# A change to a kernel

A Trainium2 kernel in raw Bass. Each change is traced through the code before it is run; then its result is given, and at the end why.

## The kernel

This version passes the check below. Parts that the changes do not touch are left out, as marked.

~~~python
import math
import concourse.bass as bass
from concourse import mybir
from contextlib import ExitStack
P = 128
F32 = mybir.dt.float32
BF16 = mybir.dt.bfloat16
I32 = mybir.dt.int32
ALU = mybir.AluOpType
ACT = mybir.ActivationFunctionType
AX = mybir.AxisListType
def gnn_ffn_program(nc, x, src, dst, edge_type, rel_w, h_bias, loop_w, wr, br, w1, b1, w2, b2, out):
    N, D = x.shape
    E = src.shape[0]
    R = rel_w.shape[0]
    H = w1.shape[1]
    KC = D // P
    HC = H // P
    NB = -(-N // P)
    LAST = N - (NB - 1) * P
    CH = 7
    NCH = NB // CH
    ACT_TILES = 4
    J = 3
    EP = 128
    GE = J * EP
    WHOLE_PAIR = J * P
    PAIRS_FULL = E // WHOLE_PAIR
    SLOTS = 8
    RING = 16
    STAGES = 2
    TURNS = (2, 3)
    LAG = 2
    AHEAD = 7
    NG_FULL = E // GE
    NG = -(-E // GE)
    NGT = -(-NG // 8) * 8
    LOAD = 8
    CONSTS = 7
    GT = 5
    ROW = GT * P
    W = P // R
    KR = KC * R
    OPEN = P + W
    WAIT_CLEAR = 3
    LOOP, LOOP_TAKE, CLOSE, CLEAR, RELATION, ENTER, DEVIATE, NORM = -1, 0, 1, 2, 2, 4, 5, 6
    TURN, TURN_TAKE, UP, GELU, DOWN, LEAVE = 7, 8, 9, 10, 12, 13
    TICKS = NG + LAG + LEAVE
    def closing_group(b):
        share = (b + 1) * P / N
        if share >= 1:
            return NG - 1
        spread = 5 * math.sqrt(E * share * (1 - share))
        return min(NG - 1, math.ceil((share * E + spread) / GE) - 1)
# ... lines 55 to 58 left out
    DVE_DIGITS = 10
    SELECTED = max(1, int(0.5 * N)) - 1
    SCALE = 0.7071067811865476
    EPS = 1e-5
    FFN_STEPS = 7
    BANK = 512
    assert NB == NCH * CH and NCH % 2 == 1 and NGT <= GT * P and W * R == P
    ctx = ExitStack()
    with ctx:
        def sb(name, shape, dt=F32):
            return ctx.enter_context(nc.sbuf_tensor(name, shape, dt))
        def sem(name):
            return ctx.enter_context(nc.semaphore(name))
        table = nc.dram_tensor("normed_table", [NB * P, D], F32).ap()
        table_chunks = table.rearrange("(c p v) d -> c p v d", p=P, v=CH)
        residual = nc.dram_tensor("residual", [NB * P, D], F32).ap()
        residual_chunks = residual.rearrange("(c v p) d -> c p v d", p=P, v=CH)
        acc = sb("acc", [P, NB, D])
# ... lines 77 to 85 left out
        hidden = sb("hidden", [P, HC, P])
        flat = acc[:, :, :].rearrange("p b d -> p (b d)")
        def edge_area(k):
            return flat[:, k * GT * GE:(k + 1) * GT * GE]
        src_s, type_s, dst_s = (edge_area(k).bitcast(I32).rearrange("p (t e) -> p t e", t=GT) for k in range(3))
        src_f, key_s = (edge_area(k).rearrange("p (t e) -> p t e", t=GT) for k in (3, 4))
        def row_area(k, dt=F32):
            a = flat[0:1, k * ROW:(k + 1) * ROW]
            return a if dt is F32 else a.bitcast(dt)
        gmin_i, block_i = row_area(0, I32), row_area(1, I32)
        offset_i, parity_i = row_area(2, I32), row_area(3, I32)
        block_f, below, beyond = row_area(4), row_area(5), row_area(6)
        lowest_block, highest_block = (flat[0:1, 5 * GT * GE + k * ROW:5 * GT * GE + k * ROW + NG] for k in range(2))
        ring_rows = messages[:, :, :].rearrange("p s (v d) -> p (s v) d", d=D)
        closed_rows = closed[:, :, :].rearrange("p k n -> p (k n)").rearrange("p (v d) -> p v d", d=D)
        chunk_rows = [ring_rows[:, c * CH:(c + 1) * CH, :] for c in range(NCH - 1)] + [closed_rows[:, 0:CH, :]]
        loop_sb = sb("loop_sb", [P, KC, D])
        normed_x = sb("normed_x", [P, D])
        normed_x_t = sb("normed_x_t", [P, KC, P])
        x_block = sb("x_block", [P, D])
        resid = sb("resid", [P, D])
        position = sb("position", [1, NGT], I32)
        stage = sb("stage", [P, STAGES, D])
        flag_i = sb("flag_i", [1, 1], I32)
        regular = sb("regular", [P, 1])
        bad = sb("bad", [P, 1])
        violations = sb("violations", [1, 1])
        normed = sb("normed", [P, D])
        normed_t = sb("normed_t", [P, KC, P])
        x1 = sb("x1", [P, D])
        stats = sb("stats", [P, 6])
        moments = sb("moments", [P, 2])
        deviation = sb("deviation", [P, 1])
# ... lines 119 to 121 left out
        one = sb("one", [P, 1])
        ident = sb("ident", [P, P])
        iota0 = sb("iota0", [P, P])
        part = sb("part", [P, 1])
        bias_b = sb("bias_b", [P, D])
        b2_b = sb("b2_b", [P, D])
        wr_b = sb("wr_b", [P, D])
# ... lines 129 to 132 left out
        one_rows = one[:, 0:1].broadcast_to([P, P])
        def areas(of):
            at = [0]
            def take(n, dt=F32):
                a = of[:, at[0]:at[0] + n]
                at[0] += n
                return a if dt is F32 else a.bitcast(dt)
            return take
# ... lines 141 to 151 left out
        routing = sb("routing", [P, 15 * NB + P + 5 * 15 + 7 + 9 * NB + NB + 1])
        rt = areas(routing)
        compared = rt(15 * NB).rearrange("p (d b) -> p d b", d=15)
        before = rt(P)
        pick_counts, digits, candidates, reached, enough = (rt(15) for _ in range(5))
        above_count, floor_, passed, quota, real, pad_key, minus = (rt(1) for _ in range(7))
        tied, above, key_hi, key_lo, zeros, keep = (rt(NB) for _ in range(6))
        key_i, sign_i, half_i = (rt(NB, I32) for _ in range(3))
        tie_base = rt(NB + 1)
        banks = [ctx.enter_context(nc.psum_tensor(f"bank{i}", [P, BANK], F32)) for i in range(8)]
        columns = banks[7][:, 0:P]
        pads_set = sem("pads_set")
        node_pad_set = sem("node_pad_set")
        consts = sem("consts")
        src_in = sem("src_in")
        edges_in = sem("edges_in")
        x_in = [sem(f"x_in{c}") for c in range(NCH - 1)]
        x_last_in = sem("x_last_in")
        loop_in = sem("loop_in")
        rel_in = sem("rel_in")
        small_in = sem("small_in")
        ffn_w_in = sem("ffn_w_in")
        norm_step = sem("norm_step")
        norm_deviation = sem("norm_deviation")
        norm_scaled = sem("norm_scaled")
        norm_ready = sem("norm_ready")
        norm_pool_ready = sem("norm_pool_ready")
        stored = sem("stored")
        acc_ready = sem("acc_ready")
        x_block_in = sem("x_block_in")
        resid_ready = sem("resid_ready")
        resid_stored = sem("resid_stored")
        bounds_set = sem("bounds_set")
        resid_in = [sem(f"resid_in{c}") for c in range(NCH)]
        normed_x_in = sem("normed_x_in")
        loop_turned = sem("loop_turned")
        loop_t_ready = sem("loop_t_ready")
        src_f_ready = sem("src_f_ready")
        index_step = sem("index_step")
        keys_flat = sem("keys_flat")
        slab_turned = sem("slab_turned")
        slab_taken = sem("slab_taken")
# ... lines 194 to 196 left out
        row_step = sem("row_step")
        tables_ready = sem("tables_ready")
        sums_clear = sem("sums_clear")
        columns_ready = sem("columns_ready")
        gathered = [sem(f"gathered{i}") for i in range(RING)]
        onehot_ready = sem("onehot_ready")
        summed = sem("summed")
# ... lines 204 to 210 left out
        agg_taken = sem("agg_taken")
# ... lines 212 to 248 left out
        def _(sp):
# ... lines 250 to 255 left out
            def store(c):
                sp.wait_ge(norm_ready, c + 1)
                sp.wait_ge(norm_pool_ready, c + 1)
                sp.dma_start(table_chunks[c], chunk_rows[c]).then_inc(stored, 16)
            for c in range(NCH):
                store(c)
            for to, a in ((bias_b, h_bias), (b2_b, b2)):
                sp.dma_start(to[:, :], a.rearrange("(o d) -> o d", o=1).broadcast_to([P, D])).then_inc(small_in, 16)
            sp.dma_start(wr_b[:, :], wr.rearrange("d o -> o d").broadcast_to([P, D])).then_inc(small_in, 16)
            sp.dma_start(br_b[:, :], br.rearrange("(o d) -> o d", o=1).broadcast_to([P, 1])).then_inc(small_in, 16)
            sp.dma_start(b1_col[:, :], b1.rearrange("(m p) -> p m", p=P),
                         allow_slow_non_contiguous=True).then_inc(small_in, 16)
            for k in range(KC):
                sp.dma_start(rel_sb[:, k, :].rearrange("p (r o) -> p r o", r=R),
                             rel_w[:, k * P:(k + 1) * P, :].rearrange("r p o -> p r o")).then_inc(rel_in, 16)
            sp.dma_start(w1_sb[:, :, :], w1.rearrange("(k p) h -> p k h", p=P)).then_inc(ffn_w_in, 16)
            sp.dma_start(w2_sb[:, :, :], w2.rearrange("(m p) d -> p m d", p=P)).then_inc(ffn_w_in, 16)
            table_blocks = table.rearrange("(b p) d -> b p d", p=P)
            residual_blocks = residual.rearrange("(b p) d -> b p d", p=P)
            x_blocks = x[0:(NB - 1) * P, :].rearrange("(b p) d -> b p d", p=P)
            sp.wait_ge(stored, 16 * NCH)
            sp.dma_start(normed_x[:, :], table_blocks[0]).then_inc(normed_x_in, 16)
            sp.dma_start(x_block[:, :], x_blocks[0]).then_inc(x_block_in, 16)
            def keep_residual(b):
                sp.wait_ge(resid_ready, b + 1)
                sp.dma_start(residual_blocks[b], resid[:, :]).then_inc(resid_stored, 16)
            for b in range(1, NB):
                sp.wait_ge(loop_turned, b)
                sp.dma_start(normed_x[:, :], table_blocks[b]).then_inc(normed_x_in, 16)
                sp.wait_ge(agg_taken, b + 1)
                if b < NB - 1:
                    sp.dma_start(x_block[:, :], x_blocks[b]).then_inc(x_block_in, 16)
                else:
                    sp.dma_start(x_block[0:LAST, :], x[(NB - 1) * P:N, :]).then_inc(x_block_in, 16)
                keep_residual(b - 1)
            keep_residual(NB - 1)
            sp.wait_ge(summed, NG)
            sp.wait_ge(agg_ready, NB + 1)
            sp.wait_ge(resid_stored, 16 * NB)
            for c in range(NCH):
                sp.dma_start(chunk_rows[c], residual_chunks[c]).then_inc(resid_in[c], 16)
            for q in range(NB // 4):
                sp.wait_ge(output_ready, 4 * q + 4)
                sp.dma_start(out[4 * q * P:4 * (q + 1) * P, :].rearrange("(b p) d -> p b d", p=P),
                             acc[:, 4 * q:4 * q + 4, :]).then_inc(written, 16)
            sp.wait_ge(output_ready, NB)
            sp.dma_start(out[(NB - 1) * P:N, :], acc[0:LAST, NB - 1, :]).then_inc(written, 16)
            sp.wait_ge(written, 16 * (NB // 4 + 1))
        @block.gpsimd
        def _(pool):
            nc.gpsimd.memset(src_s[:, GT - 1, :], 0).then_inc(pads_set, 1)
            pool.wait_ge(pads_set, 1)
            nc.gpsimd.memset(closed_rows[P - 32:P, 0:CH, :], 0.0).then_inc(node_pad_set, 1)
            x_chunks = x[0:last_first * P, :].rearrange("(c p v) d -> c p v d", p=P, v=CH)
            for c in range(NCH - 1):
# ... lines 311 to 313 left out
                           x[last_first * P:last_first * P + last_whole * CH, :].rearrange("(p v) d -> p v d", v=CH)).then_inc(x_last_in, 16)
            pool.dma_start(closed_rows[last_whole:last_whole + 1, 0:last_rest, :],
                           x[N - last_rest:N, :].rearrange("(p v) d -> p v d", p=1)).then_inc(x_last_in, 16)
            nc.gpsimd.memset(dst_s[:, GT - 1, :], -1).then_inc(pads_set, 1)
            nc.gpsimd.memset(type_s[:, GT - 1, :], 0).then_inc(pads_set, 1)
            pool.wait_ge(pads_set, 3)
            for a, to in ((dst, dst_s), (edge_type, type_s)):
                pool.dma_start(to[:, 0:full_tiles, :], a[0:full_tiles * P * GE].rearrange("(t p e) -> p t e", p=P, e=GE)).then_inc(edges_in, 16)
                pool.dma_start(to[0:rest, full_tiles, :], a[full_tiles * P * GE:NG_FULL * GE].rearrange("(p e) -> p e", e=GE)).then_inc(edges_in, 16)
                pool.dma_start(to[rest:rest + 1, full_tiles, 0:E - NG_FULL * GE],
                               a[NG_FULL * GE:E].rearrange("(p e) -> p e", p=1)).then_inc(edges_in, 16)
            nc.gpsimd.memset(ident[:, :], 0.0).then_inc(node_pad_set, 1)
            nc.gpsimd.memset(eps[:, :], EPS).then_inc(consts, 1)
            nc.gpsimd.memset(zero[:, :], 0.0).then_inc(consts, 1)
            nc.gpsimd.memset(one[:, :], 1.0).then_inc(consts, 1)
            nc.gpsimd.iota(iota0[:, :], [[1, P]], base=0, channel_multiplier=0,
                           allow_small_or_imprecise_dtypes=True).then_inc(consts, 1)
            nc.gpsimd.iota(part[:, :], [[0, 1]], base=0, channel_multiplier=1,
                           allow_small_or_imprecise_dtypes=True).then_inc(consts, 1)
            nc.gpsimd.iota(block_first[:, :], [[P, NB]], base=0, channel_multiplier=0,
                           allow_small_or_imprecise_dtypes=True).then_inc(consts, 1)
            pool.wait_ge(node_pad_set, 2)
            nc.gpsimd.affine_select(out=ident[:, :], in_=ident[:, :], compare_op=ALU.not_equal, fill=1.0,
                                    base=0, pattern=[[-1, P]], channel_multiplier=1).then_inc(consts, 1)
            pool.wait_ge(src_in, 16 * 3)
            nc.gpsimd.tensor_copy(src_f, src_s).then_inc(src_f_ready, 1)
            for c in range(NCH):
                pool.wait_ge(norm_scaled, 2 * c + 2)
                pool.sem_inc(pool_carrier, 1)
                for v in range(ACT_TILES, CH):
                    last = nc.gpsimd.tensor_scalar(chunk_rows[c][:, v, :], chunk_rows[c][:, v, :], chunk_rstd[:, c, v:v + 1],
                                                   chunk_shift[:, c, v:v + 1], ALU.mult, ALU.add)
                last.then_inc(norm_pool_ready, 1)
            nc.gpsimd.memset(sums[:, :, :], 0.0).then_inc(sums_clear, 1)
            pool.wait_ge(src_f_ready, 1)
            for k, of, lag in ((0, lowest_block, 0), (1, highest_block, WAIT_CLEAR)):
                for b in range(NB + 1):
                    first = closes[b - 1] + 1 + lag if b else 0
                    last = min(closes[b] + 1 + lag if b < NB else NG, NG)
                    if first < last:
                        nc.gpsimd.memset(of[:, first:last], float(b + k)).then_inc(bounds_set, 1)
            last_row = pool.to_reg(NB * P - 1)
            def gather(g):
                if g >= RING:
                    pool.wait_ge(summed, g - RING + 1)
                for j in range(J):
                    pool.indirect_dma_start(messages[0:EP, g % RING, j * D:(j + 1) * D], None, table,
                                            bass.IndirectOffsetOnAxis(ap=gather_rows[0:EP, g, j:j + 1], axis=0)).then_inc(gathered[g % RING], 16)
            pool.wait_ge(stored, 16 * NCH)
            pool.wait_ge(slab_taken, GT)
            pool.sem_inc(pool_carrier, 1)
            for g in range(RING):
                gather(g)
            pool.wait_ge(tables_ready, 1)
            flag = pool.value_load(flag_i[0:1, 0:1], min_val=0, max_val=1)
            def general_load(g, whole):
                for to, a in ((edge_src, src), (edge_type_i, edge_type), (edge_dst, dst)):
                    for first, n, parts in (((0, J, P),) if whole else ((0, (E - g * WHOLE_PAIR) // P, P),
                                                                       ((E - g * WHOLE_PAIR) // P, 1, (E - g * WHOLE_PAIR) % P))):
                        if n == 0 or parts == 0:
                            continue
                        piece = a[0:PAIRS_FULL * WHOLE_PAIR].rearrange("(g j p) -> g p j", p=P, j=J)[g] if whole else \
                            a[g * WHOLE_PAIR + first * P:g * WHOLE_PAIR + first * P + n * parts].rearrange("(j p) -> p j", p=parts)
                        pool.dma_start(to[0:parts, first:first + n], piece,
                                       allow_slow_non_contiguous=True).then_inc(general_in, 16)
            def general_gather():
                for j in range(J):
                    pool.indirect_dma_start(general_rows_sb[:, j * D:(j + 1) * D], None, table,
                                            bass.IndirectOffsetOnAxis(ap=edge_src[:, j:j + 1], axis=0),
                                            bounds_check=last_row).then_inc(general_rows, 16)
            with pool.If(flag > 0):
# ... lines 385 to 392 left out
                pool.wait_ge(general_added, PAIRS_FULL * NB + 1)
                nc.gpsimd.memset(edge_src[:, :], 0).then_inc(general_pads, 1)
                nc.gpsimd.memset(edge_type_i[:, :], 0).then_inc(general_pads, 1)
                nc.gpsimd.memset(edge_dst[:, :], -1).then_inc(general_pads, 1)
                pool.wait_ge(general_pads, 3)
                general_load(PAIRS_FULL, False)
# ... lines 399 to 404 left out
        def _(act):
            for s in (ffn_norm_t, ffn_gelu, slot_cleared):
                act.sem_inc(s, 1)
            def deviate_chunk(c):
                act.wait_ge(norm_step, 2 * CH * (c + 1))
                nc.scalar.activation(chunk_deviation[:, c, :], chunk_moments[:, c, :, 1], ACT.Sqrt, bias=eps[:, 0:1]).then_inc(norm_deviation, 1)
            def norm_chunk(c):
                act.wait_ge(norm_scaled, 2 * c + 2)
                act.sem_inc(wait_carrier, 1)
                for v in range(ACT_TILES):
                    last = nc.scalar.activation(chunk_rows[c][:, v, :], chunk_rows[c][:, v, :], ACT.Identity,
                                                bias=chunk_shift[:, c, v:v + 1], scale=chunk_rstd[:, c, v:v + 1])
                last.then_inc(norm_ready, 1)
            def take_tables(kind):
                for n in range(kind * GT, (kind + 1) * GT):
                    k, t = n // GT, n % GT
                    to = (gather_rows, keys)[k]
                    width = min(P, NGT - t * P)
                    act.wait_ge(slab_turned, n + 1)
                    nc.scalar.activation(to[0:EP, t * P:t * P + width, :].rearrange("p g j -> p j g"),
                                         banks[n % 2][0:EP, 0:J * P].rearrange("p (j g) -> p j g", j=J)[:, :, 0:width],
                                         ACT.Copy).then_inc(slab_taken, 1)
            act.wait_ge(consts, CONSTS)
            deviate_chunk(0)
            for c in range(NCH):
# ... lines 430 to 435 left out
            def stage_group(g):
                act.wait_ge(summed, g + 1)
                nc.scalar.activation(stage[:, g % STAGES, :], banks[g % STAGES][:, 0:D], ACT.Copy).then_inc(staged, 1)
            def close(b):
                act.wait_ge(carried, b + 1)
                act.wait_ge(agg_ready, b + 1)
                nc.scalar.activation(closed[:, :, :], sums[:, :, (b & 1) * OPEN:(b & 1) * OPEN + P], ACT.Copy).then_inc(closed_ready, 1)
            def clear(b):
                act.wait_ge(closed_ready, b + 1)
                nc.scalar.activation(sums[:, :, (b & 1) * OPEN:(b & 1) * OPEN + OPEN],
                                     zero[:, 0:1].unsqueeze(1).broadcast_to([P, KR, OPEN]), ACT.Copy).then_inc(slot_cleared, 1)
            def loop_take(b):
                act.wait_ge(loop_turned, b + 1)
                act.wait_ge(agg_ready, b + 1)
                nc.scalar.activation(normed_x_t[:, :, :].rearrange("p k n -> p (k n)"), banks[4][:, 0:D],
                                     ACT.Copy).then_inc(loop_t_ready, 1)
            def ffn_deviate(b):
                act.wait_ge(ffn_step, FFN_STEPS * b + 3)
                nc.scalar.activation(deviation[:, :], moments[:, 1:2], ACT.Sqrt, bias=eps[:, 0:1]).then_inc(ffn_deviation, 1)
            def ffn_turn_take(b):
                act.wait_ge(ffn_turned, b + 2)
                act.wait_ge(ffn_up, b + 1)
                nc.scalar.activation(normed_t[:, :, :].rearrange("p k n -> p (k n)"), banks[4][:, 0:D],
                                     ACT.Copy).then_inc(ffn_norm_t, 1)
            def ffn_activate(b, half):
                if half == 0:
                    act.wait_ge(ffn_up, b + 2)
                    act.wait_ge(ffn_down, b + 1)
                for m in range(half * HC // 2, (half + 1) * HC // 2):
                    last = nc.scalar.activation(hidden[:, m, :], banks[5 + m // 4][:, m % 4 * P:(m % 4 + 1) * P],
                                                ACT.Gelu_apprx_tanh, bias=b1_col[:, m:m + 1])
                if half == 1:
                    last.then_inc(ffn_gelu, 1)
            act.wait_ge(small_in, 16 * 5)
            act.wait_ge(tables_ready, 1)
            nc.scalar.activation(acc[:, :, :], bias_b[:, :].unsqueeze(1).broadcast_to([P, NB, D]), ACT.Copy).then_inc(acc_ready, 1)
            for g in range(TICKS):
                if g < NG:
                    stage_group(g)
                if g - CLOSE in closing:
                    close(closing[g - CLOSE])
                if g - CLEAR in closing:
                    clear(closing[g - CLEAR])
                if g - DEVIATE in closing:
                    ffn_deviate(closing[g - DEVIATE])
                if g - TURN_TAKE in closing:
                    ffn_turn_take(closing[g - TURN_TAKE])
                if g - LOOP_TAKE in closing:
# ... lines 484 to 487 left out
            def digit_signs(r, keys):
                act.wait_ge(candidates_ready, r + 1)
                for d in range(DVE_DIGITS, 15):
                    last = nc.scalar.activation(compared[:, d, :], keys, ACT.Sign, bias=candidates[:, d:d + 1], scale=-1.0,
                                                accum_out=pick_counts[:, d:d + 1])
                last.then_inc(signs_in, 1)
# ... lines 494 to 498 left out
        def _(pe):
# ... lines 500 to 502 left out
            def turn_tables(k):
                slab = (src_f, key_s)[k]
                pe.wait_ge((src_f_ready, keys_flat)[k], 1)
                for t in range(GT):
                    n = k * GT + t
                    if n > 1:
                        pe.wait_ge(slab_taken, n - 1)
                    for j in range(J):
                        last = nc.tensor.transpose(banks[n % 2][0:EP, j * P:(j + 1) * P], slab[:, t, j * EP:(j + 1) * EP], ident[:, :])
                    last.then_inc(slab_turned, 1)
# ... lines 513 to 520 left out
            pe.wait_ge(slab_taken, 2 * GT)
            nc.tensor.matmul(banks[0][:, 0:1], one_rows, bad[:, :], start=True, stop=True).then_inc(bad_total, 1)
            pe.wait_ge(tables_ready, 1)
            def general_pair(g):
                for j in range(J):
                    n = J * g + j
                    pe.wait_ge(general_rows, 16 * J * (g + 1))
                    pe.wait_ge(general_message, n + 1)
                    for k in range(KC):
                        last = nc.tensor.transpose(banks[5][:, k * P:(k + 1) * P],
                                                   general_rows_sb[:, j * D + k * P:j * D + (k + 1) * P], ident[:, :])
                    last.then_inc(general_turned, 1)
                    pe.wait_ge(general_t, n + 1)
                    for q in range(4):
                        for k in range(KC):
                            last = nc.tensor.matmul(banks[q][:, :], normed_t[:, k, :], rel_sb[:, k, q * BANK:(q + 1) * BANK],
                                                    start=(k == 0), stop=(k == KC - 1))
                    last.then_inc(general_products, 1)
                pe.wait_ge(general_message, J * g + J + 1)
                pe.sem_inc(wait_carrier, 1)
                with pe.Fori(0, NB) as b:
                    n = g * NB + b
                    pe.wait_ge(general_onehot, n + 1)
                    for j in range(J):
                        last = nc.tensor.matmul(banks[4][:, 0:D], onehot[:, SLOTS - 1, j, :], general_messages[:, j * D:(j + 1) * D],
                                                start=(j == 0), stop=(j == J - 1))
                    last.then_inc(general_summed, 1)
# ... lines 548 to 552 left out
            def sum_group(g):
                slot = g % RING
                if g % 2 == 0:
                    pe.wait_ge(onehot_ready, g // 2 + 1)
                pe.wait_ge(gathered[slot], 16 * J * (g // RING + 1))
                for j in range(J):
                    last = nc.tensor.matmul(banks[g % STAGES][:, 0:D], onehot[0:EP, g % SLOTS, j, :],
                                            messages[0:EP, slot, j * D:(j + 1) * D], start=(j == 0), stop=(j == J - 1))
                last.then_inc(summed, 1)
            def turn_group(g):
                if g >= 2:
                    pe.wait_ge(sum_taken, g - 1)
                pe.wait_ge(staged, g + 1)
                for k in range(KC):
                    last = nc.tensor.transpose(banks[TURNS[g % 2]][:, k * P:(k + 1) * P],
                                               stage[:, g % STAGES, k * P:(k + 1) * P], ident[:, :])
                last.then_inc(turned, 1)
            def loop_turn(b):
                pe.wait_ge(normed_x_in, 16 * b + 16)
                pe.wait_ge(ffn_norm_t, b + 1)
                for k in range(KC):
                    last = nc.tensor.transpose(banks[4][:, k * P:(k + 1) * P], normed_x[:, k * P:(k + 1) * P], ident[:, :])
                last.then_inc(loop_turned, 1)
            def relation_products(b, k):
                if b == 0 and k == 0:
                    pe.wait_ge(rel_in, 16 * KC)
                    pe.wait_ge(loop_in, 16)
                if k == 0:
                    pe.wait_ge(closed_ready, b + 1)
                    pe.wait_ge(loop_t_ready, b + 1)
                for r in range(R):
                    nc.tensor.matmul(banks[4][:, 0:D], closed[:, k * R + r, :], rel_sb[:, k, r * D:(r + 1) * D],
                                     start=(k == 0 and r == 0), stop=False)
                last = nc.tensor.matmul(banks[4][:, 0:D], normed_x_t[:, k, :], loop_sb[:, k, :],
                                        start=False, stop=(k == KC - 1))
                if k == KC - 1:
                    last.then_inc(agg_ready, 1)
            def ffn_turn(b):
                pe.wait_ge(ffn_norm, b + 1)
                for k in range(KC):
                    last = nc.tensor.transpose(banks[4][:, k * P:(k + 1) * P], normed[:, k * P:(k + 1) * P], ident[:, :])
                last.then_inc(ffn_turned, 1)
            def ffn_first(b, first=0, past=HC):
                if b == 0 and first == 0:
                    pe.wait_ge(ffn_w_in, 32)
# ... lines 598 to 605 left out
                if past == HC:
                    last.then_inc(ffn_up, 1)
            def ffn_second(b, first=0, past=HC):
                if first == 0:
                    pe.wait_ge(ffn_gelu, b + 2)
                for m in range(first, past):
                    last = nc.tensor.matmul(banks[5][:, 0:D], hidden[:, m, :], w2_sb[:, m, :],
                                            start=(m == 0), stop=(m == HC - 1))
                if past == HC:
                    last.then_inc(ffn_down, 1)
# ... lines 616 to 643 left out
            nc.tensor.matmul(banks[1][:, 0:NB], one_rows, tied[:, :], start=True, stop=True)
            nc.tensor.matmul(banks[2][:, 0:NB], before[:, :], tied[:, :], start=True, stop=True).then_inc(counts_out, 1)
        @block.vector
        def _(dve):
            V = nc.vector
# ... lines 649 to 651 left out
            def link(s, ins):
                count[s.name] = count.get(s.name, 0) + 1
                ins.then_inc(s, 1)
                dve.wait_ge(s, count[s.name])
            def moments_of(c):
                for v in range(CH):
                    V.bn_stats(chunk_stats[:, c, v, :], chunk_rows[c][:, v, :]).then_inc(norm_step, 1)
                dve.wait_ge(norm_step, 2 * CH * c + CH)
                dve.sem_inc(wait_carrier, 1)
                for v in range(CH):
                    V.bn_aggr(chunk_moments[:, c, v, :], chunk_stats[:, c, v, :]).then_inc(norm_step, 1)
            def factors_of(c):
                dve.wait_ge(norm_deviation, c + 1)
                V.reciprocal(chunk_rstd[:, c, :], chunk_deviation[:, c, :]).then_inc(norm_scaled, 1)
                dve.wait_ge(norm_scaled, 2 * c + 1)
                V.scalar_tensor_tensor(chunk_shift[:, c, :], chunk_moments[:, c, :, 0], -1.0, chunk_rstd[:, c, :], ALU.mult, ALU.mult).then_inc(norm_scaled, 1)
            def index(ins):
                link(index_step, ins)
            def row(ins):
                link(row_step, ins)
            def index_stage():
# ... lines 673 to 682 left out
                index(V.tensor_tensor(key_s, dst_s, gmin.unsqueeze(2).broadcast_to([P, GT, GE]), ALU.subtract))
                V.scalar_tensor_tensor(key_s, type_s, float(W), key_s, ALU.mult, ALU.add).then_inc(keys_flat, 1)
                index(V.tensor_scalar(gspan, gspan, float(W), None, ALU.is_ge))
                index(V.tensor_reduce(bad[:, :], gspan, AX.X, ALU.add))
            def window_stage():
                dve.wait_ge(src_f_ready, 1)
                dve.wait_ge(spread, 1)
                V.tensor_copy(gmin_i[:, 0:BANK], banks[4][0:1, :]).then_inc(row_step, 1)
                V.tensor_copy(gmin_i[:, BANK:ROW], banks[7][0:1, 0:ROW - BANK]).then_inc(row_step, 1)
                count[row_step.name] = 2
                dve.wait_ge(row_step, 2)
                row(V.tensor_scalar(offset_i, gmin_i, P - 1, None, ALU.bitwise_and))
                row(V.tensor_scalar(block_i, gmin_i, P.bit_length() - 1, None, ALU.logical_shift_right))
                row(V.tensor_copy(block_f, block_i))
            def order_stage():
# ... lines 698 to 704 left out
                row(V.tensor_tensor(block_f[:, 0:NG], block_f[:, 0:NG], lowest_block, ALU.max))
                row(V.tensor_tensor(block_f[:, 0:NG], block_f[:, 0:NG], highest_block, ALU.min))
                row(V.tensor_copy(block_i, block_f))
                row(V.tensor_scalar(parity_i, block_i, 1, None, ALU.bitwise_and))
                row(V.scalar_tensor_tensor(offset_i, parity_i, float(OPEN), offset_i, ALU.mult, ALU.add))
                row(V.tensor_copy(position[:, :], offset_i[:, 0:NGT]))
            def load_moments(c):
                if c < NCH - 1:
                    dve.wait_ge(x_in[c], 16)
                else:
                    dve.wait_ge(x_last_in, 32)
                moments_of(c)
            load_moments(0)
            for c in range(NCH):
                if c + 1 < NCH:
                    load_moments(c + 1)
                factors_of(c)
            index_stage()
            window_stage()
            order_stage()
            dve.wait_ge(bad_total, 1)
            row(V.tensor_scalar(regular[:, :], banks[0][:, 0:1], 0.0, None, ALU.is_equal))
            row(V.tensor_scalar(flag_i[:, :], regular[0:1, :], -1.0, 1.0, ALU.mult, ALU.add))
            dve.sem_inc(tables_ready, 1)
            def build(q):
                u = 2 * q % SLOTS
                V.tensor_tensor(onehot[0:EP, u:u + 2, :, :].rearrange("p u j c -> p (u j) c"),
                                columns[0:EP, :].unsqueeze(1).broadcast_to([EP, 2 * J, P]),
                                keys[0:EP, 2 * q:2 * q + 2, :].rearrange("p g j -> p (g j)").unsqueeze(2).broadcast_to([EP, 2 * J, P]),
                                ALU.is_equal).then_inc(onehot_ready, 1)
            V.tensor_copy(columns, iota0[:, :]).then_inc(columns_ready, 1)
            dve.wait_ge(columns_ready, 1)
            dve.wait_ge(slab_taken, 2 * GT)
            build(0)
            dve.wait_ge(sums_clear, 1)
            flag = dve.value_load(flag_i[0:1, 0:1], min_val=0, max_val=1)
            with dve.If(flag > 0):
                dve.wait_ge(acc_ready, 1)
                for s in (general_message, general_cast):
                    dve.sem_inc(s, 1)
                def general_pair(g):
                    dve.wait_ge(general_rows, 16 * J * (g + 1))
                    V.tensor_copy(edge_type_f[:, :], edge_type_i[:, :]).then_inc(general_cast, 1)
                    V.tensor_copy(edge_dst_f[:, :], edge_dst[:, :]).then_inc(general_cast, 1)
                    dve.wait_ge(general_cast, (2 + J * R) * g + 3)
                    for j in range(J):
                        n = J * g + j
                        V.tensor_scalar(of_relation[:, :], iota0[:, 0:R], edge_type_f[:, j:j + 1], None, ALU.is_equal).then_inc(general_cast, 1)
                        dve.wait_ge(general_turned, n + 1)
                        V.tensor_copy(normed_t[:, :, :].rearrange("p k n -> p (k n)"), banks[5][:, 0:D]).then_inc(general_t, 1)
                        dve.wait_ge(general_products, n + 1)
                        for r in range(R):
                            done = (2 + J * R) * g + 3 + j * R + r + 1
                            dve.wait_ge(general_cast, done)
                            to = general_messages[:, j * D:(j + 1) * D]
                            product = banks[r // 2][:, r % 2 * D:(r % 2 + 1) * D]
                            if r == 0:
                                ins = V.tensor_scalar(to, product, of_relation[:, 0:1], None, ALU.mult)
                            else:
                                ins = V.scalar_tensor_tensor(to, product, of_relation[:, r:r + 1], to, ALU.mult, ALU.add)
                            ins.then_inc(general_message if r == R - 1 else general_cast, 1)
                        dve.wait_ge(general_message, n + 2)
                        dve.sem_inc(wait_carrier, 1)
                    with dve.Fori(0, NB) as b:
                        n = g * NB + b
                        dve.wait_ge(general_added, n + 1)
                        V.tensor_scalar(shifted[:, :], edge_dst_f[:, :], block_first[:, bass.ds(b, 1)], None,
                                        ALU.subtract).then_inc(general_shift, 1)
                        dve.wait_ge(general_shift, n + 1)
                        for j in range(J):
                            last = V.tensor_scalar(onehot[:, SLOTS - 1, j, :], iota0[:, :], shifted[:, j:j + 1], None, ALU.is_equal)
                        last.then_inc(general_onehot, 1)
                        dve.wait_ge(general_summed, n + 1)
                        V.scalar_tensor_tensor(acc[:, b, :], banks[4][:, 0:D], SCALE, acc[:, b, :],
                                               ALU.mult, ALU.add).then_inc(general_added, 1)
                with dve.Fori(0, PAIRS_FULL + 1) as g:
                    general_pair(g)
                dve.wait_ge(general_added, (PAIRS_FULL + 1) * NB + 1)
            def load_places(g):
                registers = [dve.alloc_register(f"place{g + n}") for n in range(LOAD)]
                dve.load(registers, position[0:1, g:g + LOAD])
                return [dve.snap(register, donate=True, min_val=0, max_val=OPEN + P - 1) for register in registers]
            def add_group(g, places):
                dve.wait_ge(turned, g + 1)
                to = bass.ds(places[g % LOAD], W)
                if g:
                    dve.wait_ge(sum_taken, g)
                if g - 1 in closed_at:
                    dve.wait_ge(carried, closed_at[g - 1] + 1)
                if g - 1 - WAIT_CLEAR in closed_at:
                    dve.wait_ge(slot_cleared, closed_at[g - 1 - WAIT_CLEAR] + 2)
                V.scalar_tensor_tensor(sums[:, :, to], banks[TURNS[g % 2]][:, 0:D].rearrange("p (n m) -> p n m", m=W),
                                       regular[:, 0:1], sums[:, :, to], ALU.mult, ALU.add).then_inc(sum_taken, 1)
            def carry(b):
                slot = (b & 1) * OPEN
                dve.wait_ge(sum_taken, closes[b] + 1)
                dve.wait_ge(slot_cleared, b + 1)
                V.tensor_tensor(sums[:, :, OPEN - slot:OPEN - slot + W], sums[:, :, slot + P:slot + P + W],
                                sums[:, :, OPEN - slot:OPEN - slot + W], ALU.add).then_inc(carried, 1)
            def step(b, n, ins):
                ins.then_inc(ffn_step, 1)
                dve.wait_ge(ffn_step, FFN_STEPS * b + n)
            def ffn_enter(b):
                dve.wait_ge(agg_ready, b + 2)
                dve.wait_ge(x_block_in, 16 * b + 16)
                V.scalar_tensor_tensor(x1[:, :], banks[4][:, 0:D], SCALE, x_block[:, :], ALU.mult, ALU.add).then_inc(agg_taken, 1)
                dve.wait_ge(agg_taken, b + 2)
                step(b, 1, V.tensor_tensor(x1[:, :], x1[:, :], acc[:, b, :], ALU.add))
                step(b, 2, V.bn_stats(stats[:, :], x1[:, :]))
                V.bn_aggr(moments[:, :], stats[:, :]).then_inc(ffn_step, 1)
            def ffn_normalize(b):
                dve.wait_ge(ffn_step, FFN_STEPS * b + 3)
                dve.wait_ge(ffn_deviation, b + 1)
                step(b, 4, V.reciprocal(rstd[:, 0:1], deviation[:, :]))
                dve.wait_ge(ffn_turned, b + 1)
                V.tensor_scalar(normed[:, :], x1[:, :], moments[:, 0:1], rstd[:, 0:1],
                                ALU.subtract, ALU.mult).then_inc(ffn_norm, 1)
                dve.wait_ge(ffn_norm, b + 1)
                if b:
                    dve.wait_ge(resid_stored, 16 * b)
                V.tensor_tensor(resid[:, :], x1[:, :], normed[:, :], ALU.add).then_inc(resid_ready, 1)
                dve.wait_ge(resid_ready, b + 1)
                dve.sem_inc(ffn_step, 1)
                V.tensor_tensor_reduce(out=x1[:, :], in0=normed[:, :], in1=wr_b[:, :], scale=1.0, scalar=0.0,
                                       op0=ALU.mult, op1=ALU.add, accum_out=w_block[:, 0:1]).then_inc(ffn_step, 1)
                dve.wait_ge(ffn_step, FFN_STEPS * b + 6)
                V.tensor_scalar(w_all[:, b:b + 1], w_block[:, 0:1], br_b[:, 0:1], None, ALU.add).then_inc(ffn_step, 1)
            def ffn_leave(b):
                dve.wait_ge(ffn_step, FFN_STEPS * b + 7)
                dve.wait_ge(ffn_down, b + 2)
                V.tensor_tensor(acc[:, b, :], banks[5][:, 0:D], b2_b[:, :], ALU.add).then_inc(ffn_done, 1)
                dve.wait_ge(ffn_done, 2 * b + 2)
                V.tensor_scalar(acc[:, b, :], acc[:, b, :], w_all[:, b:b + 1],
                                None, ALU.mult).then_inc(ffn_done, 1)
            def routing_constants():
                link(pick_step, V.tensor_scalar(before[:, :], iota0[:, :], part[:, 0:1], None, ALU.is_gt))
                link(pick_step, V.memset(zeros[:, :], 0.0))
                link(pick_step, V.tensor_scalar(real[:, :], part[:, :], float(LAST), None, ALU.is_lt))
                link(pick_step, V.tensor_scalar(pad_key[:, :], real[:, :], 40000.0, -40000.0, ALU.mult, ALU.add))
                link(pick_step, V.tensor_scalar(digits[:, :], iota0[:, 0:15], 1.0, None, ALU.add))
                link(pick_step, V.memset(tie_base[:, 0:1], 0.0))
                link(pick_step, V.memset(floor_[:, :], -32768.5))
                link(pick_step, V.memset(minus[:, :], -1.0))
                link(pick_step, V.memset(enough[:, 0:DVE_DIGITS], float(SELECTED)))
                link(pick_step, V.memset(enough[:, DVE_DIGITS:15], float(2 * SELECTED - P * NB)))
            dve.wait_ge(small_in, 16 * 5)
            routing_constants()
            dve.wait_ge(acc_ready, 1)
            for q in range(1, (AHEAD + 1) // 2):
                build(q)
            for g in range(TICKS):
                n = g - LAG
                if 0 <= n < NG:
                    if n % LOAD == 0:
                        places = load_places(n)
                    add_group(n, places)
                    if n % 2 == 1 and n + AHEAD < NG:
                        build((n + AHEAD) // 2)
                if g in closing:
                    carry(closing[g])
# ... lines 865 to 879 left out
            def radix_round(r, keys, shift):
                V.tensor_scalar(candidates[:, :], digits[:, :], float(1 << shift), floor_[:, 0:1], ALU.mult, ALU.add).then_inc(candidates_ready, 1)
                dve.wait_ge(candidates_ready, r + 1)
                link(pick_step, V.tensor_tensor(compared[:, 0:DVE_DIGITS, :], keys.unsqueeze(1).broadcast_to([P, DVE_DIGITS, NB]),
                                                candidates[:, 0:DVE_DIGITS].unsqueeze(2).broadcast_to([P, DVE_DIGITS, NB]), ALU.is_ge))
                V.tensor_reduce(pick_counts[:, 0:DVE_DIGITS], compared[:, 0:DVE_DIGITS, :], AX.X, ALU.add).then_inc(counts_in, 1)
                dve.wait_ge(counts_out, r + 1)
                link(pick_step, V.tensor_tensor(reached[:, :], banks[0][:, 0:15], enough[:, :], ALU.is_ge))
                link(pick_step, V.tensor_reduce(passed[:, :], reached[:, :], AX.X, ALU.add))
                link(pick_step, V.scalar_tensor_tensor(floor_[:, :], passed[:, :], float(1 << shift), floor_[:, :], ALU.mult, ALU.add))
# ... lines 890 to 915 left out
            for b in range(NB):
# ... lines 917 to 919 left out
                V.scalar_tensor_tensor(acc[:, b, :], acc[:, b, :], keep[:, b:b + 1], chunk_rows[c][:, v, :],
                                       ALU.mult, ALU.add).then_inc(output_ready, 1)
_NAMES = ["x", "src", "dst", "edge_type_8", "L0_gnn_weight", "L0_gnn_h_bias", "L0_gnn_loop_weight",
          "L0_ffn_wr", "L0_ffn_br", "L0_ffn_w1", "L0_ffn_b1", "L0_ffn_w2", "L0_ffn_b2"]
def kernel(**inputs):
# ... lines 925 to 930 left out
    for name in _NAMES:
        a = _np.ascontiguousarray(inputs[name])
        arrays[f"in_{name}"] = a
        args.append(nc.dram_tensor(f"in_{name}", a.shape, _mybir.dt.from_np(a.dtype), kind="ExternalInput").ap())
    shape = _np.shape(inputs["x"])
    args.append(nc.dram_tensor("node_out", shape, _mybir.dt.float32, kind="ExternalOutput").ap())
# ... lines 937 to 940 left out
~~~

## The check

Each version is built for the chip and then run in the instruction-level simulator with its race detector on. The run must end, and the outputs must be finite and agree with the reference within bounds. A version can fail by a data race, a semaphore race, a deadlock, NaN or inf, wrong values, a read of memory that it has not written, or a refusal by the build. The simulator fills memory that was never written with NaN and refuses most reads of bytes that still belong to an earlier tile. The race detector takes semaphore waits and drains, with what follows from them, as order. Queue order serves between TensorE's matmuls and transposes, except in the row-tile case below; on another engine it does not order a compute instruction's write after an earlier compute instruction's read, whatever the distance. It also counts as data races, when nothing orders them, two engines on one PSUM bank and 32-partition quadrant, reads included; two matmuls from different row tiles of one tiling mode into one bank and quadrant; and two Pool instructions in which different Q7 cores both read or both write the same 16 partitions, the cores being counted from each operand's start partition. A wait on an engine's compute instruction covers its earlier compute instructions. Most reads of SBUF or PSUM bytes last written under another tensor's name are refused, padding included.

## Change 1, to the kernel above

~~~diff
--- before.py
+++ after.py
@@ -20,6 +20,7 @@
     LAST = N - (NB - 1) * P
     CH = 7
     NCH = NB // CH
+    QUADS = -(-NB // 4)
     ACT_TILES = 4
     J = 3
     EP = 128
@@ -27,7 +28,8 @@
     WHOLE_PAIR = J * P
     PAIRS_FULL = E // WHOLE_PAIR
     SLOTS = 8
-    RING = 16
+    RING = 14
+    QUAD = 4
     STAGES = 2
     TURNS = (2, 3)
     LAG = 2
@@ -100,10 +102,9 @@
         closed_rows = closed[:, :, :].rearrange("p k n -> p (k n)").rearrange("p (v d) -> p v d", d=D)
         chunk_rows = [ring_rows[:, c * CH:(c + 1) * CH, :] for c in range(NCH - 1)] + [closed_rows[:, 0:CH, :]]
         loop_sb = sb("loop_sb", [P, KC, D])
-        normed_x = sb("normed_x", [P, D])
+        normed_x = sb("normed_x", [P, QUAD, D])
         normed_x_t = sb("normed_x_t", [P, KC, P])
-        x_block = sb("x_block", [P, D])
-        resid = sb("resid", [P, D])
+        resid = sb("resid", [P, QUAD, D])
         position = sb("position", [1, NGT], I32)
         stage = sb("stage", [P, STAGES, D])
         flag_i = sb("flag_i", [1, 1], I32)
@@ -161,6 +162,7 @@
         banks = [ctx.enter_context(nc.psum_tensor(f"bank{i}", [P, BANK], F32)) for i in range(8)]
         columns = banks[7][:, 0:P]
         pads_set = sem("pads_set")
+        acc_pad_set = sem("acc_pad_set")
         node_pad_set = sem("node_pad_set")
         consts = sem("consts")
         src_in = sem("src_in")
@@ -177,8 +179,7 @@
         norm_ready = sem("norm_ready")
         norm_pool_ready = sem("norm_pool_ready")
         stored = sem("stored")
-        acc_ready = sem("acc_ready")
-        x_block_in = sem("x_block_in")
+        x_acc_in = sem("x_acc_in")
         resid_ready = sem("resid_ready")
         resid_stored = sem("resid_stored")
         bounds_set = sem("bounds_set")
@@ -270,28 +271,31 @@
                              rel_w[:, k * P:(k + 1) * P, :].rearrange("r p o -> p r o")).then_inc(rel_in, 16)
             sp.dma_start(w1_sb[:, :, :], w1.rearrange("(k p) h -> p k h", p=P)).then_inc(ffn_w_in, 16)
             sp.dma_start(w2_sb[:, :, :], w2.rearrange("(m p) d -> p m d", p=P)).then_inc(ffn_w_in, 16)
-            table_blocks = table.rearrange("(b p) d -> b p d", p=P)
-            residual_blocks = residual.rearrange("(b p) d -> b p d", p=P)
-            x_blocks = x[0:(NB - 1) * P, :].rearrange("(b p) d -> b p d", p=P)
+            def quad(of, q):
+                first, past = QUAD * q, min(QUAD * (q + 1), NB)
+                return of[first * P:past * P, :].rearrange("(b p) d -> p b d", p=P), past - first
+            def load_normed(q):
+                rows, n = quad(table, q)
+                sp.dma_start(normed_x[:, 0:n, :], rows).then_inc(normed_x_in, 16)
+            def keep_residual(q):
+                rows, n = quad(residual, q)
+                sp.wait_ge(resid_ready, min(QUAD * (q + 1), NB))
+                sp.dma_start(rows, resid[:, 0:n, :]).then_inc(resid_stored, 16)
             sp.wait_ge(stored, 16 * NCH)
-            sp.dma_start(normed_x[:, :], table_blocks[0]).then_inc(normed_x_in, 16)
-            sp.dma_start(x_block[:, :], x_blocks[0]).then_inc(x_block_in, 16)
-            def keep_residual(b):
-                sp.wait_ge(resid_ready, b + 1)
-                sp.dma_start(residual_blocks[b], resid[:, :]).then_inc(resid_stored, 16)
-            for b in range(1, NB):
-                sp.wait_ge(loop_turned, b)
-                sp.dma_start(normed_x[:, :], table_blocks[b]).then_inc(normed_x_in, 16)
-                sp.wait_ge(agg_taken, b + 1)
-                if b < NB - 1:
-                    sp.dma_start(x_block[:, :], x_blocks[b]).then_inc(x_block_in, 16)
-                else:
-                    sp.dma_start(x_block[0:LAST, :], x[(NB - 1) * P:N, :]).then_inc(x_block_in, 16)
-                keep_residual(b - 1)
-            keep_residual(NB - 1)
+            load_normed(0)
+            sp.wait_ge(tables_ready, 1)
+            sp.wait_ge(acc_pad_set, 1)
+            for q in range(NB // QUAD):
+                sp.dma_start(acc[:, QUAD * q:QUAD * (q + 1), :], quad(x, q)[0]).then_inc(x_acc_in, 16)
+            sp.dma_start(acc[0:LAST, NB - 1, :], x[(NB - 1) * P:N, :]).then_inc(x_acc_in, 16)
+            for q in range(1, QUADS):
+                sp.wait_ge(loop_turned, QUAD * q)
+                load_normed(q)
+                keep_residual(q - 1)
+            keep_residual(QUADS - 1)
             sp.wait_ge(summed, NG)
             sp.wait_ge(agg_ready, NB + 1)
-            sp.wait_ge(resid_stored, 16 * NB)
+            sp.wait_ge(resid_stored, 16 * QUADS)
             for c in range(NCH):
                 sp.dma_start(chunk_rows[c], residual_chunks[c]).then_inc(resid_in[c], 16)
             for q in range(NB // 4):
@@ -467,8 +471,6 @@
                 if half == 1:
                     last.then_inc(ffn_gelu, 1)
             act.wait_ge(small_in, 16 * 5)
-            act.wait_ge(tables_ready, 1)
-            nc.scalar.activation(acc[:, :, :], bias_b[:, :].unsqueeze(1).broadcast_to([P, NB, D]), ACT.Copy).then_inc(acc_ready, 1)
             for g in range(TICKS):
                 if g < NG:
                     stage_group(g)
@@ -568,10 +570,11 @@
                                                stage[:, g % STAGES, k * P:(k + 1) * P], ident[:, :])
                 last.then_inc(turned, 1)
             def loop_turn(b):
-                pe.wait_ge(normed_x_in, 16 * b + 16)
+                if b % QUAD == 0:
+                    pe.wait_ge(normed_x_in, 16 * (b // QUAD) + 16)
                 pe.wait_ge(ffn_norm_t, b + 1)
                 for k in range(KC):
-                    last = nc.tensor.transpose(banks[4][:, k * P:(k + 1) * P], normed_x[:, k * P:(k + 1) * P], ident[:, :])
+                    last = nc.tensor.transpose(banks[4][:, k * P:(k + 1) * P], normed_x[:, b % QUAD, k * P:(k + 1) * P], ident[:, :])
                 last.then_inc(loop_turned, 1)
             def relation_products(b, k):
                 if b == 0 and k == 0:
@@ -714,6 +717,7 @@
                 else:
                     dve.wait_ge(x_last_in, 32)
                 moments_of(c)
+            V.memset(acc[P - 32:P, NB - 1, :], 0.0).then_inc(acc_pad_set, 1)
             load_moments(0)
             for c in range(NCH):
                 if c + 1 < NCH:
@@ -739,7 +743,7 @@
             dve.wait_ge(sums_clear, 1)
             flag = dve.value_load(flag_i[0:1, 0:1], min_val=0, max_val=1)
             with dve.If(flag > 0):
-                dve.wait_ge(acc_ready, 1)
+                dve.wait_ge(x_acc_in, 16 * (NB // QUAD + 1))
                 for s in (general_message, general_cast):
                     dve.sem_inc(s, 1)
                 def general_pair(g):
@@ -806,10 +810,11 @@
                 dve.wait_ge(ffn_step, FFN_STEPS * b + n)
             def ffn_enter(b):
                 dve.wait_ge(agg_ready, b + 2)
-                dve.wait_ge(x_block_in, 16 * b + 16)
-                V.scalar_tensor_tensor(x1[:, :], banks[4][:, 0:D], SCALE, x_block[:, :], ALU.mult, ALU.add).then_inc(agg_taken, 1)
+                if b == 0:
+                    dve.wait_ge(x_acc_in, 16 * (NB // QUAD + 1))
+                V.scalar_tensor_tensor(x1[:, :], banks[4][:, 0:D], SCALE, acc[:, b, :], ALU.mult, ALU.add).then_inc(agg_taken, 1)
                 dve.wait_ge(agg_taken, b + 2)
-                step(b, 1, V.tensor_tensor(x1[:, :], x1[:, :], acc[:, b, :], ALU.add))
+                step(b, 1, V.tensor_tensor(x1[:, :], x1[:, :], bias_b[:, :], ALU.add))
                 step(b, 2, V.bn_stats(stats[:, :], x1[:, :]))
                 V.bn_aggr(moments[:, :], stats[:, :]).then_inc(ffn_step, 1)
             def ffn_normalize(b):
@@ -820,9 +825,9 @@
                 V.tensor_scalar(normed[:, :], x1[:, :], moments[:, 0:1], rstd[:, 0:1],
                                 ALU.subtract, ALU.mult).then_inc(ffn_norm, 1)
                 dve.wait_ge(ffn_norm, b + 1)
-                if b:
-                    dve.wait_ge(resid_stored, 16 * b)
-                V.tensor_tensor(resid[:, :], x1[:, :], normed[:, :], ALU.add).then_inc(resid_ready, 1)
+                if b and b % QUAD == 0:
+                    dve.wait_ge(resid_stored, 16 * (b // QUAD))
+                V.tensor_tensor(resid[:, b % QUAD, :], x1[:, :], normed[:, :], ALU.add).then_inc(resid_ready, 1)
                 dve.wait_ge(resid_ready, b + 1)
                 dve.sem_inc(ffn_step, 1)
                 V.tensor_tensor_reduce(out=x1[:, :], in0=normed[:, :], in1=wr_b[:, :], scale=1.0, scalar=0.0,
@@ -849,7 +854,6 @@
                 link(pick_step, V.memset(enough[:, DVE_DIGITS:15], float(2 * SELECTED - P * NB)))
             dve.wait_ge(small_in, 16 * 5)
             routing_constants()
-            dve.wait_ge(acc_ready, 1)
             for q in range(1, (AHEAD + 1) // 2):
                 build(q)
             for g in range(TICKS):
~~~

### Trace

1. Diff in order.
   - `QUADS`, `QUAD = 4` are new; `RING` goes 16 to 14 (the `messages` ring, `gathered[]`, `ring_rows`).
   - `normed_x` and `resid` become `[P, QUAD, D]`; `x_block` goes.
   - Semaphores `acc_pad_set` and `x_acc_in` replace `acc_ready` and `x_block_in`.
   - SP moves the table and residual in quads and loads `x` straight into `acc`.
   - ACT loses its `tables_ready` wait and its fill of `acc` with `bias_b`.
   - PE `loop_turn` indexes `normed_x[:, b % QUAD]` and waits once per quad.
   - DVE gets an early memset of `acc[P - 32:P, NB - 1, :]`, new waits, `ffn_enter` reading `acc` and then `bias_b`, and per-quad `resid` waits.

2. Sizes. `product = banks[r // 2][:, r % 2 * D:...]` with four 512-wide banks gives D=256, R=8, KC=2, W=16. `flat` must hold 5·1920+2·640=10880 columns, so NB·256≥10880 and NB≥43. NB is an odd multiple of 7, and the old ring of 48 rows must hold (NCH-1)·7. So NCH=7, NB=49, QUADS=13, NB//QUAD=12.

3. Does RING=14 still hold the node chunks? `ring_rows` has 14·3=42 rows, and chunks 0 to 5 need 6·7=42. An exact fit; chunk 6 sits in `closed_rows`.

4. Ring order. `gather(14)` waits `summed` ≥ 1, and group 0 used slot 0. `sum_group(14)` waits `gathered[0]` ≥ 16·3·2. Group 13 uses slot 13 and group 27 reuses it after `summed` ≥ 14. Gathers 0 to 13 follow `stored` ≥ 112, so the chunk stores have read the rows. The one-hot slots use `g % SLOTS`, which is independent. The later gather loop is left out, but `gather` itself is correct for any g.

5. Space. `normed_x` and `resid` grow by 3 KiB each, `x_block` frees 1 KiB: +5 KiB. The ring, by its `RING`×J×D view, loses 2·3·1024=6 KiB. No growth results.

6. The early memset covers columns 12288 to 12543 on partitions 96 to 127. Do live index areas lie there? The printed ones end at 10880 and the row areas at 4480. No printed early access meets it. Start partition 96 with 32 partitions is a quadrant.

7. Does the `x` load overtake a reader of the index areas in `acc`? SP waits `tables_ready`, the same gate the removed ACT fill had. DVE increments it after `position` was copied under `row`, whose link waits, and after `bad_total`. That matmul follows `slab_taken` ≥ 10, so the PE reads of `src_f` and `key_s` are over. Parts of `index_stage` and `order_stage` are left out; the gate is the old one.

8. Memset against the last load: `acc[0:LAST, NB - 1, :]` overlaps partitions 96 and up, and SP waits `acc_pad_set` ≥ 1 first. The chain memset, `acc_pad_set`, DMA, `x_acc_in`, DVE also orders the pad rows for DVE.

9. Are all rows of block 48 written? Rows 0 to LAST-1 and 96 to 127 are. That needs LAST≥96, or N≥6240; the 49 blocks allow 6145 to 6272. N is not printed. Before, `x_block` kept finite rows of the preceding block, so this is a new dependence. The choice of `P - 32` fits a LAST of 96 or more, but no printed line settles it. It remains a risk, not a finding.

10. `x_acc_in`: 12 quad loads plus one make 13·16=208, and both waits ask `16 * (NB // QUAD + 1)`=208. All 13 must be complete, so the mixing of sixteenths described by the Trainium skill (DMA: Bandwidth & Descriptors) cannot let a partial load pass. Quad 11 ends at row 6144, inside N.

11. `normed_x` by hand: load 0 gives 16; `loop_turn(0)` waits 16, turns 1 to 3 follow in PE order. SP waits `loop_turned` ≥ 4, then loads quad 1; turn 4 waits 32. Last: `loop_turned` ≥ 48, load of one block, turn 48 waits 16·12+16=208, the thirteenth load. Each load starts after the former was waited for and read.

12. `resid`: blocks 0 to 3 fill slots; `keep_residual(0)` waits `resid_ready` ≥ 4. Block 4 waits `resid_stored` ≥ 16 before slot 0. Block 48 waits 192. The last keep waits min(52,49)=49. Only one store is ever in flight, and the reload waits 208 before reading `residual`.

13. Can SP's order jam? Quad q's load follows keep q-2, which needs `resid_ready` ≥ 4q-4, meaning block 4q-5 normalised. The old load of block 4q followed `keep_residual(4q - 2)`, a stricter need. Block 4q's residual needs keep q-1, which needs `loop_turned` ≥ 4q and `resid_ready` ≥ 4q, both from earlier blocks. No cycle appears. The `tables_ready` wait sits after every weight load, and DVE's tables need none of the later loads.

14. Lost waits: the SP wait on `agg_taken` guarded `x_block`, now gone. Did it also order bank 4? `loop_turn(b)` still waits `ffn_norm_t` ≥ b+1; that copy follows `ffn_turn(b-1)`, which waits `ffn_norm` ≥ b, issued after DVE read bank 4. Covered.

15. ACT without `tables_ready`: its first loop work, `stage_group(0)`, waits `summed` ≥ 1, and PE waits `tables_ready` before summing. DVE's read of bank 0 for `regular` is therefore past.

16. Values. Old: SCALE·agg + x, then + (bias + general part). New: SCALE·agg + (x + general part), then + bias. Equal up to rounding. `bias_b` is read after DVE waits `small_in` ≥ 80, and five DMAs increment it. In the general branch DVE waits 208 before adding to `acc`.

17. `ffn_leave(b)` overwrites `acc[:, b, :]` after `ffn_enter(b)` read it: `agg_taken` ≥ b+2 was waited for. Operands are one PSUM and one SBUF tensor, then two SBUF tensors starting at partition 0; both legal.

18. Forecast: a pass. The riskiest new access is the `x` load over the index areas, closed by `sp.wait_ge(tables_ready, 1)`; what remains open is the pad of block 48 should LAST be below 96.

Verdict before the run: it passes the check (chance of passing: 85 in 100).

### Result

The version passed the check. It also gave the right result on a Trainium2 chip.

## Why change 1 passed

A near version failed with a data race:

~~~text
RaceCondition: Serialization hazard (Pool instruction with Q7 core 6 writing SBUF partitions 96-111 then Pool instruction with Q7 core 0 writing SBUF partitions 96-111): the earlier instruction is Pool instruction #23 and engine Pool is only synchronized with Pool instructions through #16 when the current instruction issues; two Q7 cores both reading, or both writing, the same 16 SBUF partitions at the same time can corrupt data and hang the Pool engine (seen on trn2 hardware). Make the Pool engine wait for the earlier instruction's completion before it issues the current one.
Earlier instruction:
[cut]
~~~

From that version to this one:

~~~diff
--- before.py
+++ after.py
@@ -328,5 +328,4 @@
                                a[NG_FULL * GE:E].rearrange("(p e) -> p e", p=1)).then_inc(edges_in, 16)
             nc.gpsimd.memset(ident[:, :], 0.0).then_inc(node_pad_set, 1)
-            nc.gpsimd.memset(acc[P - 32:P, NB - 1, :], 0.0).then_inc(acc_pad_set, 1)
             nc.gpsimd.memset(eps[:, :], EPS).then_inc(consts, 1)
             nc.gpsimd.memset(zero[:, :], 0.0).then_inc(consts, 1)
@@ -719,4 +718,5 @@
                     dve.wait_ge(x_last_in, 32)
                 moments_of(c)
+            V.memset(acc[P - 32:P, NB - 1, :], 0.0).then_inc(acc_pad_set, 1)
             load_moments(0)
             for c in range(NCH):
~~~

The place likeliest to break is the new pad of block 48, `acc[P - 32:P, NB - 1, :]`, and the engine that writes it. The passing line is `V.memset(acc[P - 32:P, NB - 1, :], 0.0).then_inc(acc_pad_set, 1)`, on DVE.

The near version put that memset on Pool, straight after `nc.gpsimd.memset(ident[:, :], 0.0)`. The deciding rule comes from the check and the message: a Pool operand's Q7 cores are counted from its start partition. `ident` starts at 0, so core 6 writes partitions 96-111. The pad starts at 96, so core 0 writes the same 16. That matches the message's "core 6 ... then ... core 0". The message cuts off the instruction, so `ident` as #23 is likely. No printed wait stood between the two, and the message has Pool synchronized only through #16. The Trainium skill (GPSIMD Engine Reference) agrees that consecutive Pool instructions are no barrier between cores.

The older partial memset, `closed_rows[P - 32:P, 0:CH, :]`, follows the full `src_s` memset safely through `pool.wait_ge(pads_set, 1)`.

On DVE no Q7 cores are involved. `sp.wait_ge(acc_pad_set, 1)` orders the pad before the overlapping load of `acc[0:LAST, NB - 1, :]`, and `x_acc_in` ≥ 208 orders both before `ffn_enter` reads.

The trace in hindsight. Steps 6 to 8 and 10 carry the pass: the pad misses the printed index areas, SP waits for it, and 13 loads make 208. None asks what moving that memset to Pool would break, so the near version's hazard went unseen.

Step 2 is false in "`flat` must hold 5·1920+2·640=10880 columns, so NB·256≥10880 and NB≥43": `highest_block` ends at 9600 + 640 + `NG`, which is 10880 only if `NG` is 640. The printed bound is above 10240, so NB≥41; 49 still follows. Step 6 repeats it: "The printed ones end at 10880".

Step 9's doubt is settled for the check's input: rows between `LAST` and 96 would have held unwritten data. Step 7 rests partly on left-out lines of `index_stage` and `order_stage`, as it says.

To carry over. When a memset of a partition slice is added, check its engine: on Pool, count Q7 cores from the operand's start partition and look for a wait after the neighbouring full-height Pool write.
